# A change to a kernel

A Trainium2 kernel in raw Bass. Each change is traced through the code before it is run; then its result is given, and at the end why.

## The inputs

The reference program's inputs, by name, type and shape:

~~~text
x: float32 [2, 2048, 512]
itok_B_0_7: int32 [2]
condB_tauraws: float32 [2]
cond_256: float32 [2, 128]
condB_bn2: float32 [2]
cond_1024: float32 [2, 512]
L0_cond_weight: float32 [8, 512, 512]
L0_cond_bias: float32 [8, 512]
L1_cond_tau_ctx: float32 []
L1_cond_Wg: float32 [512, 1024]
L1_cond_bg: float32 [512]
L1_cond_Wn1: float32 [128, 512]
L1_cond_bn1: float32 [128]
L1_cond_Wsoma: float32 [512, 512]
L1_cond_bsoma: float32 [512]
L1_cond_Wtemp: float32 [512, 512]
L1_cond_btemp: float32 [512]
L1_cond_Wout: float32 [512, 512]
L1_cond_gamma: float32 [512]
L1_cond_beta: float32 [512]
~~~

## The kernel

This version passes the check below. Parts that the changes do not touch are left out, as marked.

~~~python
from contextlib import ExitStack
import concourse.bass as bass
from concourse import mybir
P = 128
E = 512
KT = E // P
N = 512
D = 2
BATCH = 2
SEQ = 2048
TPB = SEQ // N
TILES = BATCH * TPB
HI, LO = 0, 1
EPS = 1e-5
ALU = mybir.AluOpType
ACT = mybir.ActivationFunctionType
F32 = mybir.dt.float32
F32R = mybir.dt.float32r
# ... lines 19 to 26 stand in the diff
            return ctx.enter_context(nc.sbuf_tensor(name, shape, dt))
        def sem(name):
            return ctx.enter_context(nc.semaphore(name))
# ... lines 30 to 36 stand in the diff
        xs_sgs = sb("xs_sgs", [P, KT, 2, N], F32R)
        ys = sb("ys", [P, KT, 2, N], F32R)
        cts = sb("cts", [P, KT + 2, 2, N], F32R)
        h1s = sb("h1s", [P, 2, N], F32R)
        xraw = sb("xraw", [P, KT, N])
        y = sb("y", [P, KT, N])
        soma = sb("soma", [P, KT, N])
        res = sb("res", [P, KT, E])
        th = sb("th", [P, 2, N])
# ... lines 46 to 51 stand in the diff
        gamma_b = sb("gamma_b", [P, E])
        beta_b = sb("beta_b", [P, E])
        vec = sb("vec", [P, V_COLS])
# ... lines 55 to 71 stand in the diff
        mv = sb("mv", [P, KT, 2])
        veps = sb("veps", [P, KT])
        rstd = sb("rstd", [P, KT])
# ... lines 75 to 81 stand in the diff
        SLOTS = 8
        stage_in = [sem(f"stage_in{s}") for s in range(SLOTS)]
        ident_zero, ident_done = sem("ident_zero"), sem("ident_done")
        diag_done = sem("diag_done")
        w_hi, w_lo = sem("w_hi"), sem("w_lo")
        w1_hi, w1_lo = sem("w1_hi"), sem("w1_lo")
        n2_hi, n2_done = sem("n2_hi"), sem("n2_done")
        setup = sem("setup")
        mh_done = sem("mh_done")
        exp_ready, exp_done = sem("exp_ready"), sem("exp_done")
        xh, xl = sem("xh"), sem("xl")
        l0_mm, g_mm, t_mm, s_mm, o_mm = (sem(f"{n}_mm") for n in ("l0", "g", "t", "s", "o"))
        n1_mm, mod_mm, yT_mm = sem("n1_mm"), sem("mod_mm"), sem("yT_mm")
# ... lines 95 to 101 stand in the diff
        blended, bl_hi, bl_lo = sem("blended"), sem("bl_hi"), sem("bl_lo")
        t_th, sg_raw, sg_hi, sg_lo = sem("t_th"), sem("sg_raw"), sem("sg_hi"), sem("sg_lo")
        res_copied, res_beta = sem("res_copied"), sem("res_beta")
        ln_stats, ln_mv, ln_centred, ln_eps, ln_rstd, result = (
            sem(f"ln_{n}") for n in ("stats", "mv", "centred", "eps", "rstd", "result"))
        def need(eng, semaphore, count):
            if not (isinstance(count, int) and count <= 0):
                eng.wait_ge(semaphore, count)
        def bits(ap):
            return ap.bitcast(F32)
        slices = ([("subj", k, wl0[:, k], 1.0) for k in range(KT)]
                  + [(w_n1, 0, wn1[:, 0], 1.0)]
                  + [(w_soma, k, wsoma[:, k], 1.0) for k in range(KT)]
                  + [(w_g, k, wg[:, k], 1.0) for k in range(2 * KT)]
                  + [(w_temp, k, wtemp[:, k], 1.0) for k in range(KT)]
                  + [(w_out, k, wout[:, k], 0.5) for k in range(KT)])
        AT_L0, AT_N1, AT_SOMA, AT_G, AT_TEMP, AT_OUT = 0, 4, 5, 9, 17, 21
        END = len(slices)
        stage = [res[:, 0], res[:, 1], res[:, 2], res[:, 3], th[:, 0], th[:, 1], normed[:, 0], normed[:, 1]]
        block = ctx.enter_context(nc.Block())
        def tr_slot(c):
            return KT + c if c < 2 else c - 2
# ... lines 124 to 142 stand in the diff
            def store(n):
# ... lines 144 to 164 stand in the diff
        def _(pe):
            def split_mm(dst, w, a, start, stop):
                pe.matmul(dst, w[HI], a[HI], start=start, stop=False)
                pe.matmul(dst, w[HI], a[LO], start=False, stop=False)
                return pe.matmul(dst, w[LO], a[HI], start=False, stop=stop)
            def cols(w, k, o):
                return [w[:, k, h, o * P:(o + 1) * P] for h in (HI, LO)]
            def pair(a, k):
                return [a[:, k, h] for h in (HI, LO)]
            def weights(count):
                pe.wait_ge(w_lo, count)
# ... lines 176 to 187 stand in the diff
            def hidden(n):
                for k in range(KT):
                    need(pe, y_lo, n * KT + k + 1)
                    m = split_mm(psB[:, 0], [wn1[:, 0, h, k * P:(k + 1) * P] for h in (HI, LO)], pair(ys, k),
                                 k == 0, k == KT - 1)
# ... lines 193 to 211 stand in the diff
                    for k in range(KT):
                        if first and o == 0:
                            weights(AT_G + k + 1)
                        split_mm(psA[:, o], cols(wg, k, o), pair(ys, k), k == 0, False)
                    for i, k in enumerate(CTX_ORDER):
                        if o == 0:
                            need(pe, ctx_lo, n * KT + i + 1)
                            if first:
# ... lines 220 to 232 stand in the diff
                        weights(AT_TEMP + k + 1)
                    need(pe, bl_lo, n * KT + k + 1)
                    for o in range(KT):
                        if k == 0:
                            need(pe, g_th, n * KT + o + 1)
                        m = split_mm(psA[:, o], cols(wtemp, k, o), pair(cts, tr_slot(k)), k == 0, k == KT - 1)
# ... lines 239 to 257 stand in the diff
                    subject_layer(n + 1)
# ... lines 259 to 275 stand in the diff
            step(3, boundary=True)
            with pe.Fori(4, TILES - 1) as n:
                step(n)
            step(TILES - 1, last=True)
        @block.scalar
        def _(act):
# ... lines 282 to 292 stand in the diff
                else:
# ... lines 294 to 303 stand in the diff
                need(act, gated, n * KT)
                need(act, yT_mm, n * KT)
                for o in range(KT):
                    need(act, l0_mm, n * KT + o + 1)
                    act.activation(y[:, o], psB[:, o], ACT.Identity, bias=bsubj[:, b, o:o + 1])
                    act.activation(ys[:, o, HI], psB[:, o], ACT.Identity, bias=bsubj[:, b, o:o + 1]).then_inc(y_hi, 1)
            def split_ctx(n, some):
                for i in some:
                    need(act, ctx_raw, n * KT + i + 1)
                    if i == 0:
                        need(act, g_mm, n * KT)
                    if i == 2:
                        need(act, t_mm, n * KT)
                    c = CTX_ORDER[i]
                    act.activation(cts[:, c, HI], tr0[:, c % 2], ACT.Copy).then_inc(ctx_hi, 1)
# ... lines 319 to 338 stand in the diff
                if c == 0:
                    need(act, t_mm, n * KT)
# ... lines 341 to 347 stand in the diff
                    need(act, g_mm, n * KT + o + 1)
                    if o >= 2:
# ... lines 350 to 357 stand in the diff
                        split_x(late_x)
                split_blend(n, KT - 1)
            def temporal_gates(n, last=False):
                for i in range(KT + 1):
                    if i < KT:
                        need(act, t_mm, n * KT + i + 1)
                        if i < 2:
                            need(act, blended, n * KT + i + 3)
                        else:
                            need(act, sg_lo, n * KT + i - 1)
                        act.activation(th[:, i % 2], psA[:, i], ACT.Tanh,
                                       bias=half_b[:, V_BTEMP + i:V_BTEMP + i + 1], scale=0.5).then_inc(t_th, 1)
                    if i >= 1:
                        need(act, sg_raw, n * KT + i)
                        act.activation(xs_sgs[:, i - 1, HI], th[:, (i - 1) % 2], ACT.Copy).then_inc(sg_hi, 1)
            def step(n, b_next, last=False, boundary=False):
                if boundary:
                    for k in range(KT):
                        act.wait_ge(diag_done, KT + k + 1)
                        if k == 0:
                            need(act, l0_mm, n * KT + KT)
                        act.activation(wl0[:, k, HI], xraw[:, k], ACT.Copy).then_inc(w1_hi, 1)
                    gates(n, late_x=n + 1)
# ... lines 381 to 411 stand in the diff
            step(0, 0)
            with act.Fori(1, 3) as n:
                step(n, 0)
            step(3, 1, boundary=True)
            with act.Fori(4, TILES - 1) as n:
                step(n, 1)
            step(TILES - 1, 1, last=True)
        @block.gpsimd
        def _(pool):
            def split_x(n):
# ... lines 422 to 463 stand in the diff
        @block.vector
        def _(dve):
            def stt(dst, a, s, b, op0, op1):
                return dve.scalar_tensor_tensor(out=dst, in0=a, scalar=s, in1=b, op0=op0, op1=op1)
            def minus(dst, a, hi):
                return dve.tensor_tensor(dst, a, bits(hi), ALU.subtract)
            links = [0]
            const = sem("const")
            def link(ins):
# ... lines 473 to 508 stand in the diff
                else:
                    stt(dst[:, LO], stage[i % SLOTS], scale, bits(dst[:, HI]), ALU.mult, ALU.subtract).then_inc(w_lo, 1)
            def y_low(n):
                for o in range(KT):
                    need(dve, y_hi, n * KT + o + 1)
                    minus(ys[:, o, LO], y[:, o], ys[:, o, HI]).then_inc(y_lo, 1)
            def context(n, some):
                if 0 in some:
                    need(dve, ctx_kept, n * KT)
                    need(dve, bl_lo, n * KT)
                else:
                    need(dve, ctx_lo, n * KT + 2)
                for i in some:
                    c = CTX_ORDER[i]
                    dve.tensor_tensor_scan(tr0[:, c % 2], decay[:, 0:1].to_broadcast([P, N]), y[:, c],
                                           ctx_last[:, c:c + 1], ALU.mult, ALU.add).then_inc(ctx_raw, 1)
                for i in some:
                    c = CTX_ORDER[i]
                    need(dve, ctx_raw, n * KT + i + 1)
                    dve.tensor_copy(ctx_last[:, c:c + 1], tr0[:, c % 2, N - 1:N]).then_inc(ctx_kept, 1)
                    need(dve, ctx_hi, n * KT + i + 1)
                    minus(cts[:, c, LO], tr0[:, c % 2], cts[:, c, HI]).then_inc(ctx_lo, 1)
            def hidden(n):
# ... lines 532 to 546 stand in the diff
                for c in range(KT):
                    s = c % 2
                    base = n * KT * STEPS + c * STEPS
                    need(dve, g_th, n * KT + c + 1)
                    if c >= 1:
                        need(dve, blended, n * KT + c)
                    stt(th[:, s], th[:, s], 1.0, y[:, c], ALU.add, ALU.mult).then_inc(gated, 1)
                    need(dve, gated, n * KT + c + 1)
                    if c >= 2:
                        need(dve, bl_lo, n * KT + c - 1)
                    stt(tr0[:, s], th[:, s], blend[:, 0, c:c + 1], mod[:, 0], ALU.mult, ALU.mult).then_inc(trace, 1)
                    stt(tr1[:], th[:, s], blend[:, 1, c:c + 1], mod[:, 1], ALU.mult, ALU.mult).then_inc(trace, 1)
                    if c >= 1:
                        blend_low(n, c - 1)
                    for d, buf in enumerate((tr0[:, s], tr1[:])):
                        dve.wait_ge(trace, base + d + 1)
                        dve.tensor_tensor_scan(buf, decay[:, 1 + d:2 + d].to_broadcast([P, N]), buf,
                                               tr_last[:, d, c:c + 1], ALU.mult, ALU.add).then_inc(trace, 1)
                    for d, buf in enumerate((tr0[:, s], tr1[:])):
                        dve.wait_ge(trace, base + D + d + 1)
                        dve.tensor_copy(tr_last[:, d, c:c + 1], buf[:, N - 1:N]).then_inc(trace, 1)
                    dve.wait_ge(trace, base + D + D + 1)
                    dve.tensor_tensor(tr0[:, s], tr0[:, s], tr1[:], ALU.add).then_inc(blended, 1)
# ... lines 570 to 572 left out
            def soma_gate(n):
                need(dve, soma_done, n * KT + KT)
                for c in range(KT + 1):
                    if c < KT:
                        need(dve, t_th, n * KT + c + 1)
                        stt(th[:, c % 2], th[:, c % 2], 1.0, soma[:, c], ALU.add, ALU.mult).then_inc(sg_raw, 1)
                    if c >= 1:
                        need(dve, sg_hi, n * KT + c)
                        minus(xs_sgs[:, c - 1, LO], th[:, (c - 1) % 2], xs_sgs[:, c - 1, HI]).then_inc(sg_lo, 1)
            def norm(n):
                def stats_of(j):
                    need(dve, o_mm, n * KT + j + 1)
                    dve.bn_stats(stats[:, j], psA[:, j]).then_inc(ln_stats, 1)
                def aggregate(j):
                    dve.bn_aggr(mv[:, j], stats[:, j]).then_inc(ln_mv, 1)
                def centre(j):
                    need(dve, ln_mv, n * KT + j + 1)
                    stt(normed[:, j % 2], psA[:, j], mv[:, j, 0:1], gamma_b[:], ALU.subtract, ALU.mult)\
                        .then_inc(ln_centred, 1)
# ... lines 592 to 616 stand in the diff
                if not last:
                    y_low(n + 1)
                    context(n + 1, (0, 1))
                soma_gate(n)
                if not last:
                    hidden(n + 1)
                    context(n + 1, (2, 3))
                norm(n)
# ... lines 625 to 641 stand in the diff
            step(0)
            with dve.Fori(1, 3) as n:
# ... lines 644 to 650 stand in the diff
                    minus(wl0[:, k, LO], xraw[:, k], wl0[:, k, HI]).then_inc(w1_lo, 1)
                dve.wait_ge(ctx_kept, TPB * KT)
                link(dve.memset(ctx_last[:], 0.0))
            hooks.append(second_weights_low)
            step(3)
            dve.wait_ge(trace, TPB * KT * 6)
            link(dve.memset(tr_last[:], 0.0))
            with dve.Fori(4, TILES - 1) as n:
                step(n)
            step(TILES - 1, last=True)
def kernel(x, itok_B_0_7, condB_tauraws, cond_256, condB_bn2, cond_1024, L0_cond_weight, L0_cond_bias,
           L1_cond_tau_ctx, L1_cond_Wg, L1_cond_bg, L1_cond_Wn1, L1_cond_bn1, L1_cond_Wsoma, L1_cond_bsoma,
           L1_cond_Wtemp, L1_cond_btemp, L1_cond_Wout, L1_cond_gamma, L1_cond_beta):
    import numpy as np
    import concourse.bacc as bacc
    from concourse.bass_utils import run_bass_kernel_spmd
    def rows(w):
        w = np.asarray(w)
        return np.ascontiguousarray(w.T.reshape(-1, P, w.shape[0]))
    def chan(v):
        return np.asarray(v).reshape(-1, P).T
    subj = np.asarray(L0_cond_weight)
    arrays = {
        "x_t": np.ascontiguousarray(np.asarray(x).reshape(TILES, N, KT, P).transpose(0, 3, 2, 1)),
        "ids": np.asarray(itok_B_0_7).reshape(1, BATCH),
        "w_subj": np.ascontiguousarray(subj.transpose(0, 2, 1).reshape(subj.shape[0], KT, P, E)),
        "b_subj": np.ascontiguousarray(np.asarray(L0_cond_bias).reshape(-1, KT, P).transpose(0, 2, 1)),
        "w_g": rows(L1_cond_Wg),
        "w_n1": np.ascontiguousarray(rows(L1_cond_Wn1).transpose(1, 0, 2).reshape(1, P, E)),
        "w_n2": np.ascontiguousarray(np.asarray(cond_256).T),
        "w_soma": rows(L1_cond_Wsoma),
        "w_temp": rows(L1_cond_Wtemp),
        "w_out": rows(L1_cond_Wout),
# ... lines 684 to 691 stand in the diff
    nc = bacc.Bacc("TRN2", target_bir_lowering=False, num_devices=1, dynamic_dma_scratch_size=1024)
    aps = {k: nc.dram_tensor(f"in_{k}", a.shape, mybir.dt.from_np(a.dtype), kind="ExternalInput").ap()
           for k, a in arrays.items()}
    out = nc.dram_tensor("out_0", (BATCH, SEQ, E), F32, kind="ExternalOutput").ap()
    build(nc, **aps, out=out)
    r = run_bass_kernel_spmd(nc, [{f"in_{k}": a for k, a in arrays.items()}], core_ids=[0])
    return r.results[0]["out_0"]
~~~

## The check

Each version is built for the chip and then run in the instruction-level simulator with its race detector on. The run must end, and the outputs must be finite and agree with the reference within bounds. A version can fail by a data race, a semaphore race, a deadlock, NaN or inf, wrong values, a read of memory that it has not written, or a refusal by the build. The simulator fills memory that was never written with NaN and refuses most reads of bytes that still belong to an earlier tile.

## Change 1, to the kernel above

~~~diff
--- before.py
+++ after.py
@@ -19,8 +19,9 @@
 CTX_ORDER = (2, 3, 0, 1)
 V_BG, V_BSOMA, V_BTEMP, V_BN1, V_BLEND = 0, 4, 8, 12, 13
 V_COLS = 21
-S_TAU_CTX, S_TAU, S_BN2, S_COLS = 0, 1, 3, 5
-def build(nc, x_t, ids, w_subj, b_subj, w_g, w_n1, w_n2, w_soma, w_temp, w_out, vecs, scal, gamma, beta, out):
+S_COLS = 1 + D
+def build(nc, x_t, ids, w_subj, b_subj, w_g, w_n1, w_n2, w_soma, w_temp, w_out, vecs, scal, bn_2, gamma, beta, out):
+    mod_dram = nc.dram_tensor("mod_rows", (D * N,), F32).ap()
     out_v = out.rearrange("b (t j p) e -> (b t) j p e", p=P, j=KT)
     with ExitStack() as ctx:
         def sb(name, shape, dt=F32):
@@ -30,7 +31,7 @@
         wl0 = sb("wl0", [P, KT, 2, E], F32R)
         wg = sb("wg", [P, 2 * KT, 2, E], F32R)
         wn1 = sb("wn1", [P, 1, 2, E], F32R)
-        wn2 = sb("wn2", [P, D, 2, P], F32R)
+        wn2 = sb("wn2", [P, 2, P], F32R)
         wsoma = sb("wsoma", [P, KT, 2, E], F32R)
         wtemp = sb("wtemp", [P, KT, 2, E], F32R)
         wout = sb("wout", [P, KT, 2, E], F32R)
@@ -46,6 +47,7 @@
         tr0 = sb("tr0", [P, 2, N])
         tr1 = sb("tr1", [P, N])
         h1 = sb("h1", [P, N])
+        mod_row = sb("mod_row", [D, N])
         mod = sb("mod", [P, D, N])
         normed = sb("normed", [P, 2, E])
         ident = sb("ident", [P, P])
@@ -55,17 +57,19 @@
         half_b = sb("half_b", [P, V_BN1])
         bsubj = sb("bsubj", [P, BATCH, KT])
         w2raw = sb("w2raw", [P, D])
-        w2hi = sb("w2hi", [P, D])
+        w2wide = sb("w2wide", [P, P])
+        unused = sb("unused", [P, 1])
         sca = sb("sca", [P, S_COLS])
-        half_bn2 = sb("half_bn2", [P, D])
+        bn2 = sb("bn2", [D, 1])
+        half_bn2 = sb("half_bn2", [D, 1])
         decay = sb("decay", [P, 1 + D])
         exps = sb("exps", [P, 1 + D])
         bmax = sb("bmax", [P, KT])
         bexp = sb("bexp", [P, D, KT])
         bsum = sb("bsum", [P, KT])
         blend = sb("blend", [P, D, KT])
-        minus_half = sb("minus_half", [P, KT])
-        eps = sb("eps", [P, KT])
+        minus_half = sb("minus_half", [P, 1])
+        eps = sb("eps", [P, 1])
         ctx_last = sb("ctx_last", [P, KT])
         tr_last = sb("tr_last", [P, D, KT])
         stats = sb("stats", [P, KT, 6])
@@ -75,7 +79,8 @@
         idt = sb("idt", [1, BATCH], mybir.dt.int32)
         psA = ctx.enter_context(nc.psum_tensor("psA", [P, KT, N], F32))
         psB = ctx.enter_context(nc.psum_tensor("psB", [P, KT, N], F32))
-        ids_in, small_in = sem("ids_in"), sem("small_in")
+        ids_in, small_in, bsubj_in, affine_in = (sem(f"{n}_in") for n in ("ids", "small", "bsubj", "affine"))
+        x0_in = [sem(f"x0_in{c}") for c in range(KT)]
         x_in = sem("x_in")
         w1_in = sem("w1_in")
         stored = sem("stored")
@@ -95,7 +100,8 @@
         y_hi, y_lo = sem("y_hi"), sem("y_lo")
         ctx_raw, ctx_hi, ctx_lo, ctx_kept = (sem(f"ctx_{n}") for n in ("raw", "hi", "lo", "kept"))
         h1_hi, h1_lo = sem("h1_hi"), sem("h1_lo")
-        mod_th, mod_done = sem("mod_th"), sem("mod_done")
+        mod_th, mod_two = sem("mod_th"), sem("mod_two")
+        mod_sent, mod_done = sem("mod_sent"), sem("mod_done")
         soma_done = sem("soma_done")
         g_th, gated = sem("g_th"), sem("gated")
         trace = sem("trace")
@@ -124,19 +130,24 @@
         @block.sync
         def _(sp):
             sp.dma_start(idt[:], ids).then_inc(ids_in, 16)
-            sp.dma_start(xraw[:], x_t[0]).then_inc(x_in, 16)
+            def load_x0(c):
+                sp.dma_start(xraw[:, c], x_t[0, :, c]).then_inc(x0_in[c], 16)
+            load_x0(0)
             sp.wait_ge(ids_in, 16)
             sid = [sp.value_load(idt[0:1, b:b + 1], min_val=0, max_val=w_subj.shape[0] - 1) for b in range(BATCH)]
-            def subj(b, k):
-                return w_subj[bass.ds(sid[b], 1), k].rearrange("s p e -> p (s e)")
             for i, (src, k, _, _) in enumerate(slices):
                 if i >= SLOTS:
                     sp.wait_ge(w_lo, i - SLOTS + 1)
-                sp.dma_start(stage[i % SLOTS], subj(0, k) if src == "subj" else src[k]).then_inc(stage_in[i % SLOTS], 16)
+                rows_k = w_subj[bass.ds(sid[0], 1), k].rearrange("s p e -> p (s e)") if src == "subj" else src[k]
+                sp.dma_start(stage[i % SLOTS], rows_k).then_inc(stage_in[i % SLOTS], 16)
+                if i + 1 < KT:
+                    load_x0(i + 1)
                 if i == AT_N1:
                     for b in range(BATCH):
                         sp.dma_start(bsubj[:, b], b_subj[bass.ds(sid[b], 1)].rearrange("s p k -> p (s k)"))\
-                          .then_inc(small_in, 16)
+                          .then_inc(bsubj_in, 16)
+            sp.dma_start(gamma_b[:], gamma.partition_broadcast(P)).then_inc(affine_in, 16)
+            sp.dma_start(beta_b[:], beta.partition_broadcast(P)).then_inc(affine_in, 16)
             def load_x(n):
                 sp.wait_ge(xl, n * KT)
                 sp.dma_start(xraw[:], x_t[bass.ds(n, 1)].rearrange("a p k t -> p (a k) t")).then_inc(x_in, 16)
@@ -144,21 +155,33 @@
                 for j in range(KT):
                     sp.wait_ge(result, n * KT + j + 1)
                     sp.dma_start(out_v[bass.ds(n, 1), j].rearrange("a p e -> p (a e)"), res[:, j]).then_inc(stored, 16)
+            def spread_mod(n):
+                need(sp, mod_two, n + 1)
+                sp.dma_start(mod_dram.rearrange("(d n) -> d n", d=D), mod_row[:]).then_inc(mod_sent, 16)
+                need(sp, mod_sent, (n + 1) * 16)
+                need(sp, blended, n * KT)
+                sp.dma_start(mod[:].rearrange("p d n -> p (d n)"), mod_dram.partition_broadcast(P)).then_inc(mod_done, 16)
             load_x(1)
+            spread_mod(0)
             with sp.Fori(0, 2) as n:
                 load_x(n + 2)
                 store(n)
+                spread_mod(n + 1)
             sp.wait_ge(xl, 4 * KT)
             sp.dma_start(xraw[:], w_subj[bass.ds(sid[1], 1)].rearrange("s k p e -> p (s k) e")).then_inc(w1_in, 16)
             store(2)
+            spread_mod(3)
             sp.wait_ge(w1_lo, KT)
             load_x(4)
             load_x(5)
             store(3)
+            spread_mod(4)
             with sp.Fori(4, 6) as n:
                 load_x(n + 2)
                 store(n)
+                spread_mod(n + 1)
             store(6)
+            spread_mod(7)
             store(7)
             sp.wait_ge(stored, TILES * KT * 16)
         @block.tensor
@@ -176,12 +199,13 @@
             def subject_layer(n, first=False):
                 if not first:
                     need(pe, soma_done, n * KT)
-                    need(pe, res_copied, n * KT)
                 for k in range(KT):
                     if first:
                         weights(AT_L0 + k + 1)
                     need(pe, xl, n * KT + k + 1)
                     for o in range(KT):
+                        if k == 0 and o >= 2 and not first:
+                            need(pe, res_copied, n * KT + o - 3)
                         m = split_mm(psB[:, o], cols(wl0, k, o), pair(xs_sgs, k), k == 0, k == KT - 1)
                         if k == KT - 1:
                             m.then_inc(l0_mm, 1)
@@ -193,19 +217,28 @@
                 m.then_inc(n1_mm, 1)
             def modulation(n):
                 need(pe, h1_lo, n + 1)
-                for d in range(D):
-                    split_mm(psB[:, 2 + d], [wn2[:, d, h] for h in (HI, LO)], [h1s[:, h] for h in (HI, LO)],
-                             True, True).then_inc(mod_mm, 1)
+                split_mm(psB[:, 2], [wn2[:, h] for h in (HI, LO)], [h1s[:, h] for h in (HI, LO)],
+                         True, True).then_inc(mod_mm, 1)
             def soma_layer(n, first=False):
                 for o in range(KT):
+                    if o == 1:
+                        need(pe, h1_hi, n + 1)
                     if o >= 2:
                         need(pe, soma_done, n * KT + o - 1)
                     for k in range(KT):
                         if first and o == 0:
                             weights(AT_SOMA + k + 1)
-                        m = split_mm(psB[:, o % 2], cols(wsoma, k, o), pair(ys, k), k == 0, k == KT - 1)
+                        m = split_mm(psB[:, 1 - o % 2], cols(wsoma, k, o), pair(ys, k), k == 0, k == KT - 1)
                     m.then_inc(s_mm, 1)
-            def gate_layer(n, first=False):
+            def transpose_y(n, j):
+                if j == 0:
+                    need(pe, mod_th, n + 1)
+                if j >= 2:
+                    need(pe, res_copied, n * KT + j - 1)
+                for k in range(KT):
+                    m = pe.transpose(psB[:, 2 + j % 2, k * P:(k + 1) * P], y[:, k, j * P:(j + 1) * P], ident[:])
+                m.then_inc(yT_mm, 1)
+            def gate_layer(n, first=False, last=False):
                 for o in range(KT):
                     if o == 0:
                         need(pe, ln_centred, n * KT)
@@ -220,13 +253,8 @@
                                 weights(AT_G + 2 * KT)
                         m = split_mm(psA[:, o], cols(wg, KT + k, o), pair(cts, k), False, i == KT - 1)
                     m.then_inc(g_mm, 1)
-                    if o < 2:
-                        need(pe, mod_th, n * D + o + 1)
-                    else:
-                        need(pe, res_copied, n * KT + o - 1)
-                    for k in range(KT):
-                        m = pe.transpose(psB[:, 2 + o % 2, k * P:(k + 1) * P], y[:, k, o * P:(o + 1) * P], ident[:])
-                    m.then_inc(yT_mm, 1)
+                    if not last:
+                        transpose_y(n, o)
             def temporal_layer(n, first=False):
                 for k in range(KT):
                     if first:
@@ -239,19 +267,22 @@
                         if k == KT - 1:
                             m.then_inc(t_mm, 1)
             def output_layer(n, first=False):
-                for k in range(KT):
-                    if first:
-                        weights(AT_OUT + k + 1)
+                def product(k, j):
+                    return split_mm(psA[:, j], [xs_sgs[:, k, h, j * P:(j + 1) * P] for h in (HI, LO)],
+                                    pair(wout, k), k == 0, k == KT - 1)
+                for k in range(KT // 2):
                     need(pe, sg_lo, n * KT + k + 1)
                     for j in range(KT):
                         if k == 0:
                             need(pe, t_th, n * KT + j + 1)
-                        m = split_mm(psA[:, j], [xs_sgs[:, k, h, j * P:(j + 1) * P] for h in (HI, LO)],
-                                     pair(wout, k), k == 0, k == KT - 1)
-                        if k == KT - 1:
-                            m.then_inc(o_mm, 1)
+                        product(k, j)
+                need(pe, sg_lo, n * KT + KT)
+                for j in range(KT):
+                    for k in range(KT // 2, KT):
+                        m = product(k, j)
+                    m.then_inc(o_mm, 1)
             def step(n, first=False, last=False, boundary=False):
-                gate_layer(n, first)
+                gate_layer(n, first, last)
                 if boundary:
                     pe.wait_ge(w1_lo, KT)
                 if not last:
@@ -259,17 +290,22 @@
                 temporal_layer(n, first)
                 if not last:
                     hidden(n + 1)
-                output_layer(n, first)
+                else:
+                    for j in range(KT):
+                        transpose_y(n, j)
+                if first:
+                    weights(END)
+                output_layer(n)
                 if not last:
                     modulation(n + 1)
                     soma_layer(n + 1)
             subject_layer(0, first=True)
             weights(AT_N1 + 1)
             hidden(0)
-            pe.wait_ge(n2_done, D)
+            soma_layer(0, first=True)
+            pe.wait_ge(n2_done, 1)
             pe.wait_ge(ident_done, 1)
             modulation(0)
-            soma_layer(0, first=True)
             step(0, first=True)
             with pe.Fori(1, 3) as n:
                 step(n)
@@ -282,11 +318,7 @@
             act.dma_start(vec[:], vecs).then_inc(small_in, 16)
             act.dma_start(sca[:], scal.partition_broadcast(P)).then_inc(small_in, 16)
             act.dma_start(w2raw[:], w_n2).then_inc(small_in, 16)
-            act.dma_start(gamma_b[:], gamma.partition_broadcast(P)).then_inc(small_in, 16)
-            act.dma_start(beta_b[:], beta.partition_broadcast(P)).then_inc(small_in, 16)
-            act.wait_ge(exp_ready, 1)
-            act.activation(exps[:], sca[:, 0:1 + D], ACT.Exp).then_inc(exp_done, 1)
-            act.activation(bexp[:], bexp[:], ACT.Exp).then_inc(exp_done, 1)
+            act.dma_start(bn2[:], bn_2).then_inc(small_in, 16)
             def split_weight(i):
                 if i < KT:
                     act.wait_ge(diag_done, i + 1)
@@ -294,10 +326,9 @@
                     act.wait_ge(stage_in[i % SLOTS], 16 * (i // SLOTS + 1))
                 _, _, dst, scale = slices[i]
                 act.activation(dst[:, HI], stage[i % SLOTS], ACT.Copy, scale=scale).then_inc(w_hi, 1)
-            def split_x(n, first=False):
-                need(act, x_in, (n + 1) * 16)
-                if not first:
-                    need(act, o_mm, (n - 1) * KT)
+            def split_x(n):
+                need(act, x_in, n * 16)
+                need(act, o_mm, (n - 1) * KT)
                 for c in range(KT):
                     act.activation(xs_sgs[:, c, HI], xraw[:, c], ACT.Copy).then_inc(xh, 1)
             def make_y(n, b):
@@ -319,20 +350,18 @@
             def hidden(n):
                 need(act, n1_mm, n + 1)
                 need(act, h1_lo, n)
-                need(act, mod_mm, n * D)
+                need(act, mod_mm, n)
                 act.activation(h1[:], psB[:, 0], ACT.Gelu, bias=vec[:, V_BN1:V_BN1 + 1])
                 act.activation(h1s[:, HI], psB[:, 0], ACT.Gelu, bias=vec[:, V_BN1:V_BN1 + 1]).then_inc(h1_hi, 1)
             def modulation(n):
-                need(act, blended, n * KT)
-                for d in range(D):
-                    need(act, mod_mm, n * D + d + 1)
-                    act.activation(mod[:, d], psB[:, 2 + d], ACT.Tanh, bias=half_bn2[:, d:d + 1], scale=0.5)\
-                       .then_inc(mod_th, 1)
-            def soma_act(n):
+                need(act, mod_done, n * 16)
+                need(act, mod_mm, n + 1)
+                act.activation(mod_row[:], psB[0:D, 2], ACT.Tanh, bias=half_bn2[:], scale=0.5).then_inc(mod_th, 1)
+            def soma_act(n, some=range(KT)):
                 need(act, sg_raw, n * KT)
-                for o in range(KT):
+                for o in some:
                     need(act, s_mm, n * KT + o + 1)
-                    act.activation(soma[:, o], psB[:, o % 2], ACT.Gelu, bias=vec[:, V_BSOMA + o:V_BSOMA + o + 1])\
+                    act.activation(soma[:, o], psB[:, 1 - o % 2], ACT.Gelu, bias=vec[:, V_BSOMA + o:V_BSOMA + o + 1])\
                        .then_inc(soma_done, 1)
             def split_blend(n, c):
                 need(act, blended, n * KT + c + 1)
@@ -341,7 +370,10 @@
                 if c == 2:
                     need(act, g_mm, n * KT + KT)
                 act.activation(cts[:, tr_slot(c), HI], tr0[:, c % 2], ACT.Copy).then_inc(bl_hi, 1)
-            def gates(n, late_x=None):
+            def copy_residual(n, j):
+                need(act, yT_mm, n * KT + j + 1)
+                act.activation(res[:, j], psB[:, 2 + j % 2], ACT.Copy).then_inc(res_copied, 1)
+            def gates(n, late_x=None, last=False):
                 need(act, sg_lo, n * KT)
                 need(act, stored, n * KT * 16)
                 for o in range(KT):
@@ -350,8 +382,8 @@
                         need(act, blended, n * KT + o - 1)
                     act.activation(th[:, o % 2], psA[:, o], ACT.Tanh, bias=half_b[:, V_BG + o:V_BG + o + 1], scale=0.5)\
                        .then_inc(g_th, 1)
-                    need(act, yT_mm, n * KT + o + 1)
-                    act.activation(res[:, o], psB[:, 2 + o % 2], ACT.Copy).then_inc(res_copied, 1)
+                    if not last:
+                        copy_residual(n, o)
                     if o >= 1:
                         split_blend(n, o - 1)
                     if o == 2 and late_x is not None:
@@ -381,31 +413,49 @@
                 else:
                     if not last:
                         split_x(n + 1)
-                    gates(n)
+                    gates(n, last=last)
                 if not last:
                     make_y(n + 1, b_next)
                     split_ctx(n + 1, (0, 1))
                 temporal_gates(n)
+                if last:
+                    for j in range(KT):
+                        copy_residual(n, j)
                 if not last:
                     hidden(n + 1)
                     split_ctx(n + 1, (2, 3))
                     modulation(n + 1)
                     soma_act(n + 1)
-            split_x(0, first=True)
-            for i in range(AT_G):
+            for k in range(KT):
+                act.wait_ge(x0_in[k], 16)
+                act.activation(xs_sgs[:, k, HI], xraw[:, k], ACT.Copy).then_inc(xh, 1)
+                split_weight(k)
+            act.wait_ge(exp_ready, 1)
+            act.activation(exps[:], sca[:], ACT.Exp).then_inc(exp_done, 1)
+            act.activation(bexp[:], bexp[:], ACT.Exp).then_inc(exp_done, 1)
+            act.activation(unused[:], minus_half[:, 0:1], ACT.Gelu)
+            for i in range(AT_N1, AT_SOMA + 3):
                 split_weight(i)
-            act.wait_ge(small_in, 16 * 7)
+            act.wait_ge(bsubj_in, 16 * BATCH)
             make_y(0, 0)
-            for i in range(AT_G, AT_G + KT):
-                split_weight(i)
+            split_weight(AT_SOMA + 3)
+            split_weight(AT_G)
             hidden(0)
+            for i in (1, 2):
+                split_weight(AT_G + i)
+            soma_act(0, (0,))
+            for i in (3, 4):
+                split_weight(AT_G + i)
+            soma_act(0, (1,))
             split_ctx(0, (0, 1))
-            for i in range(AT_G + KT, AT_TEMP):
-                split_weight(i)
-            split_ctx(0, (2, 3))
+            split_weight(AT_G + 5)
+            soma_act(0, (2,))
+            split_weight(AT_G + 6)
+            soma_act(0, (3,))
+            split_weight(AT_G + 7)
             act.wait_ge(setup, 1)
             modulation(0)
-            soma_act(0)
+            split_ctx(0, (2, 3))
             for i in range(AT_TEMP, END):
                 split_weight(i)
             act.wait_ge(w_lo, END)
@@ -422,42 +472,37 @@
                 for c in range(KT):
                     need(pool, xh, n * KT + c + 1)
                     pool.tensor_tensor(xs_sgs[:, c, LO], xraw[:, c], bits(xs_sgs[:, c, HI]), ALU.subtract).then_inc(xl, 1)
-            def add_beta(n):
-                for j in range(KT):
+            def add_beta(n, some):
+                for j in some:
                     need(pool, res_copied, n * KT + j + 1)
                     pool.tensor_tensor(res[:, j], res[:, j], beta_b[:], ALU.add).then_inc(res_beta, 1)
             def inv_std(n):
-                need(pool, ln_mv, n * KT + KT)
                 need(pool, result, n * KT)
-                pool.tensor_tensor(veps[:], mv[:, :, 1], eps[:], ALU.add).then_inc(ln_eps, 1)
-                need(pool, ln_eps, n + 1)
-                pool.tensor_tensor(rstd[:], veps[:], minus_half[:], ALU.pow).then_inc(ln_rstd, 1)
+                for j in range(KT):
+                    need(pool, ln_mv, n * KT + j + 1)
+                    pool.tensor_tensor(veps[:, j:j + 1], mv[:, j, 1:2], eps[:], ALU.add).then_inc(ln_eps, 1)
+                    need(pool, ln_eps, n * KT + j + 1)
+                    pool.tensor_tensor(rstd[:, j:j + 1], veps[:, j:j + 1], minus_half[:], ALU.pow).then_inc(ln_rstd, 1)
             pool.memset(ident[:], 0.0).then_inc(ident_zero, 1)
             pool.wait_ge(ident_zero, 1)
             pool.affine_select(out=ident[:], in_=ident[:], compare_op=ALU.not_equal, fill=1.0, base=0,
                                pattern=[[-1, P]], channel_multiplier=1).then_inc(ident_done, 1)
             pool.memset(eps[:], EPS)
             pool.memset(minus_half[:], -0.5).then_inc(mh_done, 1)
-            split_x(0)
-            pool.wait_ge(small_in, 16 * 7)
             pool.wait_ge(mh_done, 1)
-            def step(n, last=False):
-                if not last:
+            pool.wait_ge(affine_in, 32)
+            def step(n, last=False, boundary=False):
+                if not (last or boundary):
                     split_x(n + 1)
-                add_beta(n)
+                add_beta(n, range(2))
+                if boundary:
+                    split_x(n + 1)
+                add_beta(n, range(2, KT))
                 inv_std(n)
             step(0)
             with pool.Fori(1, 3) as n:
                 step(n)
-            add_two = 3 * KT
-            for j in range(2):
-                pool.wait_ge(res_copied, add_two + j + 1)
-                pool.tensor_tensor(res[:, j], res[:, j], beta_b[:], ALU.add).then_inc(res_beta, 1)
-            split_x(4)
-            for j in range(2, KT):
-                pool.wait_ge(res_copied, add_two + j + 1)
-                pool.tensor_tensor(res[:, j], res[:, j], beta_b[:], ALU.add).then_inc(res_beta, 1)
-            inv_std(3)
+            step(3, boundary=True)
             with pool.Fori(4, TILES - 1) as n:
                 step(n)
             step(TILES - 1, last=True)
@@ -473,36 +518,34 @@
                 links[0] += 1
                 ins.then_inc(const, 1)
                 dve.wait_ge(const, links[0])
-            dve.memset(ctx_last[:], 0.0)
-            link(dve.memset(tr_last[:], 0.0))
-            dve.wait_ge(small_in, 16 * 7)
-            bl = [vec[:, V_BLEND + d * KT:V_BLEND + (d + 1) * KT] for d in range(D)]
-            link(dve.tensor_tensor(bmax[:], bl[0], bl[1], ALU.max))
-            for d in range(D):
-                m = dve.tensor_tensor(bexp[:, d], bl[d], bmax[:], ALU.subtract)
-            m.then_inc(exp_ready, 1)
-            dve.tensor_scalar(half_bn2[:], sca[:, S_BN2:S_BN2 + D], 0.5, None, ALU.mult)
-            dve.tensor_scalar(half_b[:], vec[:, 0:V_BN1], 0.5, None, ALU.mult).then_inc(setup, 1)
-            for d in range(D):
-                dve.tensor_copy(wn2[:, d, HI], w2raw[:, d:d + 1].to_broadcast([P, P])).then_inc(n2_hi, 1)
-            dve.wait_ge(n2_hi, D)
-            for d in range(D):
-                minus(wn2[:, d, LO], w2raw[:, d:d + 1].to_broadcast([P, P]), wn2[:, d, HI]).then_inc(n2_done, 1)
-            dve.wait_ge(exp_done, 2)
-            link(dve.tensor_scalar(exps[:], exps[:], 1.0, None, ALU.add))
-            link(dve.reciprocal(decay[:], exps[:]))
-            link(dve.tensor_tensor(bsum[:], bexp[:, 0], bexp[:, 1], ALU.add))
-            link(dve.reciprocal(bsum[:], bsum[:]))
-            for d in range(D):
-                link(stt(blend[:, d], bexp[:, d], 0.25, bsum[:], ALU.mult, ALU.mult))
-            def add_identity(buf, k, count):
+            def small_constants():
+                dve.memset(ctx_last[:], 0.0)
+                dve.memset(w2wide[:], 0.0)
+                link(dve.memset(tr_last[:], 0.0))
+                dve.wait_ge(small_in, 16 * 4)
+                bl = [vec[:, V_BLEND + d * KT:V_BLEND + (d + 1) * KT] for d in range(D)]
+                link(dve.tensor_tensor(bmax[:], bl[0], bl[1], ALU.max))
+                for d in range(D):
+                    m = dve.tensor_tensor(bexp[:, d], bl[d], bmax[:], ALU.subtract)
+                m.then_inc(exp_ready, 1)
+                dve.tensor_scalar(half_bn2[:], bn2[:], 0.5, None, ALU.mult)
+                dve.tensor_scalar(half_b[:], vec[:, 0:V_BN1], 0.5, None, ALU.mult).then_inc(setup, 1)
+                link(dve.tensor_copy(w2wide[:, 0:D], w2raw[:]))
+                dve.tensor_copy(wn2[:, HI], w2wide[:]).then_inc(n2_hi, 1)
+                dve.wait_ge(n2_hi, 1)
+                minus(wn2[:, LO], w2wide[:], wn2[:, HI]).then_inc(n2_done, 1)
+                dve.wait_ge(exp_done, 2)
+                link(dve.tensor_scalar(exps[:], exps[:], 1.0, None, ALU.add))
+                link(dve.reciprocal(decay[:], exps[:]))
+                link(dve.tensor_tensor(bsum[:], bexp[:, 0], bexp[:, 1], ALU.add))
+                link(dve.reciprocal(bsum[:], bsum[:]))
+                for d in range(D):
+                    link(stt(blend[:, d], bexp[:, d], 0.25, bsum[:], ALU.mult, ALU.mult))
+            def add_identity(buf, k):
                 block_k = buf[:, k * P:(k + 1) * P]
                 dve.tensor_tensor(block_k, block_k, ident[:], ALU.add).then_inc(diag_done, 1)
             def split_weight(i):
                 _, _, dst, scale = slices[i]
-                if i < KT:
-                    dve.wait_ge(stage_in[i], 16)
-                    add_identity(stage[i], i, i)
                 dve.wait_ge(w_hi, i + 1)
                 if scale == 1.0:
                     minus(dst[:, LO], stage[i % SLOTS], dst[:, HI]).then_inc(w_lo, 1)
@@ -532,15 +575,14 @@
                 need(dve, h1_hi, n + 1)
                 minus(h1s[:, LO], h1[:], h1s[:, HI]).then_inc(h1_lo, 1)
             def modulation(n):
-                for d in range(D):
-                    need(dve, mod_th, n * D + d + 1)
-                    dve.tensor_scalar(mod[:, d], mod[:, d], 2.0, None, ALU.add).then_inc(mod_done, 1)
+                need(dve, mod_th, n + 1)
+                dve.tensor_scalar(mod_row[:], mod_row[:], 2.0, None, ALU.add).then_inc(mod_two, 1)
             def blend_low(n, c):
                 need(dve, bl_hi, n * KT + c + 1)
                 minus(cts[:, tr_slot(c), LO], tr0[:, c % 2], cts[:, tr_slot(c), HI]).then_inc(bl_lo, 1)
             def traces(n):
                 STEPS = 6
-                need(dve, mod_done, n * D + D)
+                need(dve, mod_done, (n + 1) * 16)
                 need(dve, trace, n * KT * STEPS)
                 need(dve, blended, n * KT)
                 need(dve, ctx_lo, n * KT + KT)
@@ -592,25 +634,28 @@
                 def finish(j):
                     need(dve, ln_centred, n * KT + j + 1)
                     need(dve, res_beta, n * KT + j + 1)
+                    need(dve, ln_rstd, n * KT + j + 1)
                     stt(res[:, j], normed[:, j % 2], rstd[:, j:j + 1], res[:, j], ALU.mult, ALU.add)\
                         .then_inc(result, 1)
-                need(dve, ln_rstd, n)
+                need(dve, ln_rstd, n * KT)
                 need(dve, result, n * KT)
                 stats_of(0)
                 for j in range(1, KT):
                     need(dve, ln_stats, n * KT + j)
                     stats_of(j)
                     aggregate(j - 1)
+                    if j >= 3:
+                        need(dve, result, n * KT + j - 2)
+                    centre(j - 1)
+                    if j == 2:
+                        finish(0)
                 need(dve, ln_stats, n * KT + KT)
-                centre(0)
+                finish(1)
                 aggregate(KT - 1)
-                centre(1)
-                need(dve, ln_rstd, n + 1)
-                for j in range(KT):
-                    finish(j)
-                    if j + 2 < KT:
-                        need(dve, result, n * KT + j + 1)
-                        centre(j + 2)
+                need(dve, result, n * KT + 2)
+                centre(KT - 1)
+                finish(2)
+                finish(3)
             hooks = []
             def step(n, last=False):
                 traces(n)
@@ -625,17 +670,26 @@
                 if not last:
                     modulation(n + 1)
             dve.wait_ge(ident_done, 1)
-            for i in range(AT_G):
+            for k in range(KT):
+                dve.wait_ge(stage_in[k], 16)
+                add_identity(stage[k], k)
+                dve.wait_ge(xh, k + 1)
+                minus(xs_sgs[:, k, LO], xraw[:, k], xs_sgs[:, k, HI]).then_inc(xl, 1)
+                split_weight(k)
+            small_constants()
+            for i in range(AT_N1, AT_SOMA + 3):
                 split_weight(i)
             y_low(0)
-            for i in range(AT_G, AT_G + KT):
-                split_weight(i)
+            split_weight(AT_SOMA + 3)
+            split_weight(AT_G)
             hidden(0)
+            for i in range(1, 5):
+                split_weight(AT_G + i)
             context(0, (0, 1))
-            for i in range(AT_G + KT, AT_TEMP):
-                split_weight(i)
+            for i in range(5, 8):
+                split_weight(AT_G + i)
+            modulation(0)
             context(0, (2, 3))
-            modulation(0)
             for i in range(AT_TEMP, END):
                 split_weight(i)
             dve.wait_ge(w_lo, END)
@@ -644,7 +698,7 @@
                 step(n)
             dve.wait_ge(w1_in, 16)
             for k in range(KT):
-                add_identity(xraw[:, k], k, KT + k)
+                add_identity(xraw[:, k], k)
             def second_weights_low():
                 for k in range(KT):
                     dve.wait_ge(w1_hi, k + 1)
@@ -684,8 +738,8 @@
         "vecs": np.ascontiguousarray(np.concatenate(
             [chan(L1_cond_bg), chan(L1_cond_bsoma), chan(L1_cond_btemp), chan(L1_cond_bn1),
              *[chan(row) for row in np.asarray(cond_1024)]], axis=1)),
-        "scal": np.concatenate([np.asarray(L1_cond_tau_ctx).reshape(1), np.asarray(condB_tauraws),
-                                np.asarray(condB_bn2)]),
+        "scal": np.concatenate([np.asarray(L1_cond_tau_ctx).reshape(1), np.asarray(condB_tauraws)]),
+        "bn_2": np.asarray(condB_bn2).reshape(D, 1),
         "gamma": np.asarray(L1_cond_gamma),
         "beta": np.asarray(L1_cond_beta),
     }
~~~

### Trace

Step 1, the hunks in order.
- Header: S_COLS becomes 1 + D, `bn_2` becomes an argument, and DRAM tensor `mod_rows` is added.
- Buffers: `wn2` shrinks to [P, 2, P]. `mod_row` [2, N], `w2wide`, `unused` and `bn2` are new; `half_bn2` becomes [2, 1]; `minus_half` and `eps` become [P, 1].
- Semaphores: `bsubj_in`, `affine_in`, four `x0_in`, `mod_two` and `mod_sent` are added.
- SP: x tile 0 comes in four loads, gamma and beta follow the slices, and `spread_mod` is added.
- PE: `soma_layer` uses banks 1 - o%2 and precedes `modulation(0)`; `modulation` makes one product in bank 2; `transpose_y` is separated; `output_layer` is reordered.
- ACT: x is split per chunk, a `Gelu` goes into `unused`, `modulation` fills `mod_row`, and the setup is interleaved.
- Pool: setup no longer splits x(0), `inv_std` works per column, and `affine_in` is awaited.
- Host: `scal` is cut, `bn_2` is (2, 1).

Step 2, the modulation rows. ACT writes `mod_row` after `need(act, mod_done, n * 16)` and `mod_mm` n+1; DVE adds 2 and increments `mod_two`; SP writes `mod_dram`, waits `mod_sent` (n+1)*16, waits `blended` n*KT, then broadcasts into `mod`. The Trainium skill's DMA page says that one queue does not order dependent DMAs; the `mod_sent` wait stands between them. For n=1, can the DRAM write overtake the read of n=0? ACT waited `mod_done` 16 before it produced `mod_th` 2, hence `mod_two` 2, so the read had landed. The overwrite of `mod` waits `blended` 4, after every trace product of tile 0. Calls cover 0; 1, 2; 3; 4; 5, 6; 7, so eight in all, and `traces(n)` waits (n+1)*16. Closed.

Step 3, SP order. Does `spread_mod(n+1)` behind `store(n)` form a cycle? `store(n)` needs `result` from `norm(n)`, and `norm(n)` needs `mod_done` only of tile n through `traces(n)`. At the boundary `spread_mod(3)` precedes `sp.wait_ge(w1_lo, KT)`, so `traces(3)` is supplied. The last slice, i=24, waits `w_lo` 17, meaning slices 0..16, all placed on DVE before `modulation(0)`. No cycle.

Step 4, x tile 0. `x0_in[k]` 16 gates ACT, `xh` k+1 gates DVE's low part, which gives `xl` 1..4. Later `xl` comes from Pool: can those mix? Pool's `split_x(1)` needs `xh` 5, and that needs `x_in` 16 from `load_x(1)`, which waits `xl` 4. Ordered. The count `need(act, x_in, n * 16)` fits: load 1 makes 16, load 4 makes 64.

Step 5, PSUM banks. Hidden writes bank 0; soma o=0 writes bank 1, after hidden waited all `y_lo`, so all bank reads by `make_y` are over. Soma o=1 takes bank 0 after `h1_hi` n+1, which the second GELU read carries. o=2 waits `soma_done` 4n+1, the read of bank 1. Modulation uses bank 2; transpose j=0 waits `mod_th` n+1. Subject layer m=n+1, o=2 waits `res_copied` 4m-1, the copy of j=2 of the previous tile; o=3 waits 4m. Each bank is released before its writer.

Step 6, weights and small constants. `w2wide` is cleared, columns 0 and 1 copied behind a `link`, and both parts of `wn2` follow, with `n2_hi` between; `n2_done` 1 is awaited by PE. Output rows 0 and 1 hold the two modulations, read as `psB[0:D, 2]` with `half_bn2[:]` on two partitions; the wait on `setup` 1 covers `half_bn2`. `small_in` now has exactly four DMAs, and DVE waits 16 * 4. ACT's use of `sca` and `vec` follows `exp_ready`, which DVE increments after that wait.

Step 7, gamma. DVE reads `gamma_b` in `centre` without awaiting `affine_in`. Pool waits `affine_in` 32 before `split_x(1)`; PE's `subject_layer(1)` waits that `xl`; `o_mm` of tile 0 comes later on PE; `stats_of` waits `o_mm`. The chain closes it.

Step 8, ACT's added instruction: `act.activation(unused[:], minus_half[:, 0:1], ACT.Gelu)`. Who writes `minus_half`? Pool: `pool.memset(minus_half[:], -0.5).then_inc(mh_done, 1)`. Does anything order that memset before ACT's read? The waits of ACT up to this line are `x0_in[0..3]`, `diag_done` 1..4, and `exp_ready` 1. `diag_done` and `exp_ready` come from DVE. DVE's only Pool wait by then is `dve.wait_ge(ident_done, 1)`; its others are `stage_in`, `xh`, `w_hi`, `small_in` and its own links. On Pool, `ident_done` is incremented by `affine_select`, and the two memsets come after that instruction. An increment by an earlier instruction says nothing about a later one.

The only wait on `mh_done` is Pool's own, `pool.wait_ge(mh_done, 1)`. DVE's `xl` in setup no longer comes from Pool either, so no other Pool increment reaches ACT. The write of column 0 on 128 partitions by Pool and the read of it by ACT are therefore unordered. The Trainium skill's overview states that engines run independently and meet only through semaphores. The value in `unused` is never read, so no number changes; in time the memset probably comes far earlier, but the ordering is missing on every schedule.

Step 9, remaining places. `inv_std`: column j waits `ln_mv` 4n+j+1, then `ln_eps` 4n+j+1; DVE's `finish(j)` waits `ln_rstd` 4n+j+1. `norm`: centre(2) overwrites `normed` slot 0 after `result` 4n+1, centre(3) slot 1 after 4n+2. `mv` reuse waits `ln_rstd` n*KT. On the last tile, transposes 2 and 3 wait `res_copied` 29 and 30, supplied by ACT after `temporal_gates`, which needs only `t_mm`, `blended`, `sg_raw` and `sg_lo`; nothing there needs the transposes. Setup on ACT and DVE: hidden(0), `soma_act` pieces, contexts and AT_G slices appear in compatible order, so no cycle is found.

Step 10, weighing. Modulation, banks, counts and setup order hold. The fault is the table-warming GELU reading `minus_half` with no wait on `mh_done`: an unordered write and read of the same SBUF bytes, early in the run. A NaN input is only possible if the memset were late, so it ranks below. The forecast is that the race detector reports `minus_half` between Pool and ACT.

Verdict before the run: it fails with a data race (chance of passing: 13 in 100).

### Result

The version failed with a data race.

~~~text
RaceCondition: Single-core race (core 0)
READ(minus_half) without proper synchronization with prior op WRITE(minus_half) which is Pool instruction #9, but this READ is only synchronized with Pool instructions through #7.
Prior Instruction I-2834 :  PL Memset out=[dt.float32@minus_half_set:[[1, 128], [1, 1]]] mode=Const constant=3204448256  update:S[mh_done]++1
Current Instruction I-2234 : ACT Activation out=[dt.float32@unused_set:[[1, 128], [1, 1]]] in=[dt.float32@minus_half_set:[[1, 128], [1, 1]], 0, 1, 0] func=ActivationFunctionType.Gelu 
~~~

## Trying a fix

Step 8 found this fault: the ACT Gelu into `unused` reads `minus_half`, written by Pool instruction #9, while ACT is synchronized with Pool only through #7. The added Gelu line set it off; the repair makes ACT wait for `mh_done` 1.

~~~diff
--- before.py
+++ after.py
@@ -434,4 +434,5 @@
             act.activation(exps[:], sca[:], ACT.Exp).then_inc(exp_done, 1)
             act.activation(bexp[:], bexp[:], ACT.Exp).then_inc(exp_done, 1)
+            act.wait_ge(mh_done, 1)
             act.activation(unused[:], minus_half[:, 0:1], ACT.Gelu)
             for i in range(AT_N1, AT_SOMA + 3):
~~~

The increment of `mh_done` sits on the memset itself, so the wait orders the write before the read. Pool reaches that memset after waiting only for its own `ident_zero`, so no cycle arises, and a second waiter takes no count away. The one memset increments it to 1, never more. The remaining risk is a later fault that this early stop hid, in the modulation rows, the reordered setup or the norm. Chance of passing: 83 in 100.

The patched version passed the check.

The run confirms that the wait on `mh_done` removes the reported race and that nothing after it fails the check; the patched version was not run on a chip. The patch cures the fault. It keeps the whole change and gives up only the chance that ACT passes the Gelu before Pool's memset. A wait on `mh_done` in DVE before `exp_ready` would also order the read, so the wait need not stand on ACT itself, but it holds DVE too.

## Why change 1 failed

An instruction whose result nobody uses still reads its input, so when another engine writes that input, the read needs a wait that reaches the very write. The rule comes from the code and the message; the Trainium skill's overview adds that engines synchronise only through semaphores. Before the change, `minus_half` was used by Pool alone, behind its own wait.

On a chip only the checker objects: nothing printed reads `unused`, so a stale input changes no output (not run).

The trace in hindsight. The forecast was right, and by the real cause. Step 8 decided it, by following ACT's waits through DVE back to Pool.

Recounted from the code: 25 slices, so i=24 waits `w_lo` 17; subject layer o=2 waits 4m-1; last-tile transposes wait 29 and 30; eight `spread_mod` calls.

Step 8's "probably comes far earlier" is a guess about timing that no run shows.

To carry over. When a change adds an instruction, even a dummy such as an activation into an unused tile, trace who writes its input and whether a wait on the reader's engine reaches that very write, directly or through other engines; an increment on an earlier instruction of the writer's queue does not cover it.
